# PSUM placement of the folded gate-weight product during weight preparation in a fused attention and mixture-of-experts kernel

A Trainium2 kernel in raw Bass, reviewed for correctness before it was run.

## The reference

~~~python
import numpy as np
import jax
import jax.numpy as jnp
def _softmax(x, axis=-1):
    return jax.nn.softmax(x, axis=axis)
def _gelu(x):
    return jax.nn.gelu(x, approximate=True)
def _silu(x):
    return jax.nn.silu(x)
def _sigmoid(x):
    return jax.nn.sigmoid(x)
def _layernorm(x, axis=-1, eps=1e-05):
    m = jnp.mean(x, axis=axis, keepdims=True)
    v = jnp.var(x, axis=axis, keepdims=True)
    return (x - m) / jnp.sqrt(v + eps)
def _scatter_add(tgt, idx, src, axis=0):
    return tgt.at[idx].add(src)
def _segment_sum(src, seg, n):
    return jax.ops.segment_sum(src, seg, n)
kernel_name = 'mk_seq_preln_d1_jaxref_r8_c82277'
def setup_inputs(seed: int=0):
    np.random.seed(seed)
    _w = jnp.asarray
    def _L0_attn_setup():
        import jax, jax.numpy as jnp
        import numpy as np
        D_ATT_IN = 128
        NUM_HEADS = 16
        D_Q = 64
        D_V = 64
        D_MODEL = 128
        def _trunc_normal(key, shape, std):
            return jax.random.truncated_normal(key, -3.0, 3.0, shape, dtype=jnp.float32) * std
        key = jax.random.key(seed)
        k_x, k_q, k_k, k_v, k_o = jax.random.split(key, 5)
        def init_w(k, out_f, in_f):
            s = np.sqrt(2.0 / (in_f + out_f))
            return _trunc_normal(k, (out_f, in_f), s)
        return {'in_features': jax.random.normal(k_x, (4, 256, D_ATT_IN), dtype=jnp.float32), 'w_q': init_w(k_q, NUM_HEADS * D_Q, D_ATT_IN), 'w_k': init_w(k_k, NUM_HEADS * D_Q, D_ATT_IN), 'w_v': init_w(k_v, NUM_HEADS * D_V, D_ATT_IN), 'w_o': init_w(k_o, D_MODEL, NUM_HEADS * D_V)}
    _L0_attn_in = _L0_attn_setup()
    def _L0_ffn_setup():
        import jax, jax.numpy as jnp
        import numpy as np
        E, K, D, H = (8, 2, 128, 256)
        B, S = (1, 128)
        def _grouped_swiglu(x_sorted, counts, w1, w2, w3):
            if hasattr(jax.lax, 'ragged_dot'):
                gs = counts.astype(jnp.int32)
                h = jax.nn.silu(jax.lax.ragged_dot(x_sorted, w1, gs)) * jax.lax.ragged_dot(x_sorted, w3, gs)
                return jax.lax.ragged_dot(h, w2, gs)
            pos = jnp.arange(x_sorted.shape[0])
            eid = jnp.searchsorted(jnp.cumsum(counts), pos, side='right')
            out = jnp.zeros((x_sorted.shape[0], w2.shape[-1]), x_sorted.dtype)
            for e in range(w1.shape[0]):
                xm = jnp.where((eid == e)[:, None], x_sorted, 0.0)
                he = jax.nn.silu(xm @ w1[e]) * (xm @ w3[e])
                out = out + he @ w2[e]
            return out
        key = jax.random.key(seed)
        k0, k1, k2, k3, k4 = jax.random.split(key, 5)
        sD = 1.0 / np.sqrt(D)
        sH = 1.0 / np.sqrt(H)
        return {'hidden_states': jax.random.normal(k0, (B, S, D), jnp.float32), 'gate_w': jax.random.normal(k1, (E, D), jnp.float32) * sD, 'w1': jax.random.normal(k2, (E, D, H), jnp.float32) * sD, 'w2': jax.random.normal(k3, (E, H, D), jnp.float32) * sH, 'w3': jax.random.normal(k4, (E, D, H), jnp.float32) * sD}
    _L0_ffn_in = _L0_ffn_setup()
    _d = {'L0_attn_in_features': _L0_attn_in['in_features'], 'L0_attn_w_q': _L0_attn_in['w_q'], 'L0_attn_w_k': _L0_attn_in['w_k'], 'L0_attn_w_v': _L0_attn_in['w_v'], 'L0_attn_w_o': _L0_attn_in['w_o'], 'L0_ffn_gate_w': _L0_ffn_in['gate_w'], 'L0_ffn_w1': _L0_ffn_in['w1'], 'L0_ffn_w2': _L0_ffn_in['w2'], 'L0_ffn_w3': _L0_ffn_in['w3']}
    _x0 = _d['L0_attn_in_features']
    _d['L0_attn_in_features'] = jax.random.normal(jax.random.fold_in(jax.random.key(seed), 1), (4, 1024, 128), dtype=_x0.dtype)
    del _x0
    return _d
def reference(L0_attn_in_features, L0_attn_w_q, L0_attn_w_k, L0_attn_w_v, L0_attn_w_o, L0_ffn_gate_w, L0_ffn_w1, L0_ffn_w2, L0_ffn_w3):
    def _L0_attn_ref(in_features, w_q, w_k, w_v, w_o):
        import jax, jax.numpy as jnp
        import numpy as np
        D_ATT_IN = 128
        NUM_HEADS = 16
        D_Q = 64
        D_V = 64
        D_MODEL = 128
        def _trunc_normal(key, shape, std):
            return jax.random.truncated_normal(key, -3.0, 3.0, shape, dtype=jnp.float32) * std
        q = jnp.einsum('oi,bsi->bso', w_q, in_features)
        k = jnp.einsum('oi,bsi->bso', w_k, in_features)
        v = jnp.einsum('oi,bsi->bso', w_v, in_features)
        s = in_features.shape[-2]
        scores = jnp.einsum('bqd,bkd->bqk', q, k) / jnp.sqrt(jnp.asarray(k.shape[-1], q.dtype))
        causal = jnp.tril(jnp.ones((s, s), dtype=bool))
        scores = jnp.where(causal[None, :, :], scores, -jnp.inf)
        att = jax.nn.softmax(scores, axis=-1)
        ctx = jnp.einsum('bqk,bkd->bqd', att, v)
        return jnp.einsum('oi,bsi->bso', w_o, ctx)
    def _L0_ffn_ref(hidden_states, gate_w, w1, w2, w3):
        import jax, jax.numpy as jnp
        import numpy as np
        E, K, D, H = (8, 2, 128, 256)
        B, S = (1, 128)
        def _grouped_swiglu(x_sorted, counts, w1, w2, w3):
            if hasattr(jax.lax, 'ragged_dot'):
                gs = counts.astype(jnp.int32)
                h = jax.nn.silu(jax.lax.ragged_dot(x_sorted, w1, gs)) * jax.lax.ragged_dot(x_sorted, w3, gs)
                return jax.lax.ragged_dot(h, w2, gs)
            pos = jnp.arange(x_sorted.shape[0])
            eid = jnp.searchsorted(jnp.cumsum(counts), pos, side='right')
            out = jnp.zeros((x_sorted.shape[0], w2.shape[-1]), x_sorted.dtype)
            for e in range(w1.shape[0]):
                xm = jnp.where((eid == e)[:, None], x_sorted, 0.0)
                he = jax.nn.silu(xm @ w1[e]) * (xm @ w3[e])
                out = out + he @ w2[e]
            return out
        x = hidden_states.reshape(-1, D)
        N = x.shape[0]
        scores = jax.nn.softmax(x @ gate_w.T, axis=-1)
        top_scores, sel = jax.lax.top_k(scores, K)
        sel_flat = sel.T.reshape(-1)
        scores_flat = top_scores.T.reshape(-1)
        order = jnp.argsort(sel_flat, stable=True)
        tok_sorted = order % N
        scores_sorted = scores_flat[order]
        counts = jnp.bincount(sel_flat, length=E)
        x_sorted = x[tok_sorted]
        y = _grouped_swiglu(x_sorted, counts, w1, w2, w3)
        weighted = y * scores_sorted[:, None]
        out = jnp.zeros((N, D), x.dtype).at[tok_sorted].add(weighted)
        return out.reshape(hidden_states.shape)
    x = L0_attn_in_features
    x = x + _L0_attn_ref(_layernorm(x, axis=-1), L0_attn_w_q, L0_attn_w_k, L0_attn_w_v, L0_attn_w_o)
    x = x + _L0_ffn_ref(_layernorm(x, axis=-1), L0_ffn_gate_w, L0_ffn_w1, L0_ffn_w2, L0_ffn_w3)
    return x
_drawn_inputs = setup_inputs
def setup_inputs(seed=0):
    import zlib
    import numpy as np
    out = dict(_drawn_inputs(seed))
    spreads = {}
    factors = {}
    for name, (base, spread) in spreads.items():
        noise = np.random.default_rng([zlib.crc32(name.encode()), seed]).standard_normal(out[name].shape)
        drawn = base * np.exp(spread * noise) if base else spread * noise
        out[name] = jnp.asarray(drawn.astype(out[name].dtype))
    for name, factor in factors.items():
        out[name] = (out[name] * factor).astype(out[name].dtype)
    return out
~~~

## The kernel before

This version failed with a data race:

~~~text
PsumBankConflict: PSUM bank conflict (core 0): Activation READ(mixed) and the earlier PE WRITE(mixed) both use PSUM bank 6, partitions 0-31, and nothing orders them: the earlier instruction is PE instruction #25 and engine Activation is only synchronized with PE instructions through #22. Two engines may not access one 2048-byte PSUM bank within the same 32-partition quadrant at the same time, reads included and whether or not their bytes overlap (here partitions 0-127 on PE and 0-127 on Activation): the bank is one single-ported RAM per partition and the hardware does not arbitrate. On trn2 the NEFF runs to completion and NRT reports TRAINIUM_NC_ERROR_TYPE_PSUM_COLLISION (NRT_EXEC_COMPLETED_WITH_ERR, code 1004), a colliding read can return corrupted data and a colliding Activation or DVE write is mostly dropped; measured for every pairing of a PE write, an Activation read or write and a DVE read or write in one block, clean across quadrants and across banks. Order the two with a semaphore wait, or put them on different banks. (neuron-cc's scheduler fences such pairs, in a pass concourse does not run; Tile serializes the accesses to each PSUM bank.)
Prior Instruction I-1339 :  PE Matmult out=[dt.float32@mixed_set:[[512, 128], [1, 128]]] in=[dt.float32@identf_set:[[128, 128], [1, 128]], dt.float32@identf_set:[[128, 128], [1, 128]]] start_tensor_calc=True stop_tensor_calc=True tile_size=(128, 128) tile_position=(0, 0) 
[cut]
~~~

Parts that the change does not touch are left out, as marked.

~~~python
from contextlib import ExitStack
import numpy as np
import concourse.bass as bass
from concourse import mybir
P = 128
B, S, D = 4, 1024, 128
E, H, K = 8, 256, 2
F_ATT = 1024
EPS = 1e-5
N_TOK = B * S
QT = S // P
PAIR = 2
NU = PAIR * QT
N_TILES = B * QT
FC = F_ATT // P
GROUPS = [(a, 4) for a in range(0, N_TILES, 4)]
MOST = max(n for _, n in GROUPS)
NG = len(GROUPS)
HEAD, NEXT = 2, 4
ROWS_RING = 16
GROUPS_OF = {a + n: gr for gr, (a, n) in enumerate(GROUPS) for n in range(GROUPS[gr][1])}
ROW = D + 4
VG = D + E
COL_DEST, COL_W = D, D + 1
STRETCH = N_TOK + P
LANES = 8
OUT_LANES = 2 * LANES
MOST_TILES = (K * N_TOK + E * (P - 1)) // P
NT = -(-MOST_TILES // LANES) * LANES
SPARE = NT - K * N_TOK // P
HALF = 4
ROWS_HALF = K * P * sum(n for _, n in GROUPS[:HALF + 1])
NT0 = (ROWS_HALF - E * (P - 1)) // P // LANES * LANES
LISTS = [(0, NT0), (NT0, NT)]
NEAR = 16
SEG = 2 * E
NT1 = NT - NT0
assert (ROWS_HALF + E * (P - 1)) // P - NT0 <= NEAR
N_PARTS = 5
M0 = NT0 // LANES
XS_ROWS = E * STRETCH + SPARE * P
YB_ROWS = K * N_TOK + (E + SPARE) * P
MASK = -3.0e38
IN_RANGE = "counts add up to K * N_TOK, and the expert number of a list entry is clamped to E - 1"
WIDE = H // P * D
SET = 2 * H
LIST0 = 4
RING, AHEAD = 4, 3
FIN = 4
NF = N_TILES // FIN
ZF = 4
CHUNKS = [(0, 2), (4, 2), (8, 2), (12, 2), (16, 8), (18, 2), (22, 4), (28, 2)]
N_EARLY = 5
FETCH_AT = [57, 60, 63, 66, 69]
ADD_AT = [55, 58, 61, 64, 67]
WRITE_AT = [67, 70]
# ... lines 57 to 59 left out
XT_LEAD, TV_LEAD, S_LEAD = 3, 2, 1
STAT1_GROUP, STAT1_EARLY = 4, 12
WARM, WARM_ON = 5, 3
NORM1_LEAD = 4
PV_LAG, X1_LAG, NORM2_LAG = 1, 2, 3
ROUTE_LAG, RANK_LAG, PLACE_LAG = 2, 3, 3
def build(nc, x, w_q, w_k, w_v, w_o, gate_w, w1, w2, w3, out):
    f32, bf16 = mybir.dt.float32, mybir.dt.bfloat16
    i32, u32 = mybir.dt.int32, mybir.dt.uint32
    ALU, ACT, AX = mybir.AluOpType, mybir.ActivationFunctionType, mybir.AxisListType
    ds = bass.ds
    xs = nc.dram_tensor("expert_rows", (XS_ROWS, ROW), f32, kind="Internal").ap()
    yb = nc.dram_tensor("choice_rows", (YB_ROWS, D), f32, kind="Internal").ap()
    ctx = ExitStack()
    with ctx:
        def sb(name, shape, dt=f32):
            return ctx.enter_context(nc.sbuf_tensor(name, shape, dt))
        def pb(name):
            return ctx.enter_context(nc.psum_tensor(name, [P, 512], f32))
        def sem(name):
            return ctx.enter_context(nc.semaphore(name))
        X = sb("X", [P, N_TILES, D])
        W = sb("W", [P, E * SET])
        We = W[:, :].rearrange("p (e c) -> p e c", e=E)
        Wt = sb("Wt", [P, RING, SET])
        w2_sb = sb("w2_sb", [P, E * WIDE])
        A_sb, M_sb = sb("A_sb", [P, P]), sb("M_sb", [P, VG + E])
        gw_sb, gwc = sb("gw_sb", [E, D]), sb("gwc", [E, D])
        gsum, gmean = sb("gsum", [E, 1]), sb("gmean", [E, 1])
# ... lines 89 to 98 left out
        XX = sb("XX", [P, N_TILES, P])
        TL = sb("TL", [P, N_TILES, P + VG])
        first = N_TILES * (P + VG) - 4 * F_ATT
        assert first >= (NU - TV_LEAD) * (P + VG)
        TLf = TL[:, :, :].rearrange("p t c -> p (t c)")
        wq_sb, wk_sb, wo_sb, wv_sb = (TLf[:, first + n * F_ATT:first + (n + 1) * F_ATT] for n in range(4))
        wq_sb, wk_sb, wv_sb = (w.rearrange("p (c d) -> p c d", c=FC) for w in (wq_sb, wk_sb, wv_sb))
        Pr = sb("Pr", [P, 2, S])
        PT = sb("PT", [P, 2, S])
        woT = PT[:, :, :].rearrange("p z c -> p (z c)")[:, 0:FC * VG].rearrange("p (c q) -> p c q", c=FC)
        negmax, rowsum, rinv = (sb(n, [P, N_TILES]) for n in ("negmax", "rowsum", "rinv"))
        bn1, bn2 = sb("bn1", [P, N_TILES, 6]), sb("bn2", [P, N_TILES, 6])
# ... lines 111 to 140 left out
        pS = [ctx.enter_context(nc.psum_tensor(f"scores{i}", [P, 1024], f32)) for i in range(2)]
        pT, (pM, pO) = [pb("turned0"), pb("turned1")], [pb("mixed"), pb("weighed")]
        bank = [pS[0][:, 0:512], pS[0][:, 512:], pS[1][:, 0:512], pS[1][:, 512:], *pT, pM, pO]
        x_head, x_next, x_mid, x_tail = sem("x_head"), sem("x_next"), sem("x_mid"), sem("x_tail")
        wqk_lo_in, wqk_hi_in, wv_in, wo_in, gw_in, w_in = sem("wqk_lo_in"), sem("wqk_hi_in"), sem("wv_in"), sem("wo_in"), sem("gw_in"), sem("w_in")
# ... lines 146 to 169 left out
        N_DESTS = 1 + sum(len(pieces(c)) for c in range(FIN, NF))
        N_CONST, N_PADS, M_TILES = 6, 10 + K * N_DESTS, NT // LANES
# ... lines 172 to 197 left out
        def xx_bank(s):
            return pS[s % 2][:, 512:] if xx_apart(s) else pM[:, :]
        LAST_SLOT = N_TILES - 1 + LANES
        assert PLACE_LAG <= LANES
        FIRST_STORE = N_TILES + 3
# ... lines 203 to 206 left out
        def _(sp):
# ... lines 208 to 213 left out
            wqv, wkv = (w.rearrange("(p c) i -> p c i", p=P) for w in (w_q, w_k))
            for c, arrived in ((0, wqk_lo_in), (FC // 2, wqk_hi_in)):
                sp.dma_start(wq_sb[:, c:c + FC // 2, :], wqv[:, c:c + FC // 2, :]).then_inc(arrived, 16)
                sp.dma_start(wk_sb[:, c:c + FC // 2, :], wkv[:, c:c + FC // 2, :]).then_inc(arrived, 16)
            for b in range(PAIR):
                sp.dma_start(Xv[:, b, HEAD:NEXT, :], xv[:, b, HEAD:NEXT, :]).then_inc(x_next, 16)
# ... lines 220 to 277 left out
            for m in range(FETCH_AT[0] // LANES, M_TILES):
                load(m, between=True)
            for c in range(len(WRITE_AT), N_EARLY):
                write(c)
# ... lines 282 to 287 left out
        def _(pool):
# ... lines 289 to 317 left out
            def routing_constants():
                for k in range(K):
                    D_ = dests[:, :, :, :, k].rearrange("p a h c -> p (a h c)").bitcast(u32)
# ... lines 321 to 326 left out
                nc.gpsimd.iota(iota8[:, :], [[1, E]], base=0, channel_multiplier=0,
                               allow_small_or_imprecise_dtypes=True).then_inc(pads_rdy, 1)
                nc.gpsimd.iota(stretch0[:, :], [[STRETCH, E]], base=0, channel_multiplier=0,
                               allow_small_or_imprecise_dtypes=True).then_inc(pads_rdy, 1)
                nc.gpsimd.iota(iotat[:, :], [[1, NT]], base=0, channel_multiplier=0,
                               allow_small_or_imprecise_dtypes=True).then_inc(pads_rdy, 1)
                nc.gpsimd.memset(zeros[:, :], 0.0).then_inc(pads_rdy, 1)
                nc.gpsimd.memset(cum[:, :], 0.0).then_inc(pads_rdy, 1)
                nc.gpsimd.memset(taken[:, :], 0.0).then_inc(pads_rdy, 1)
                nc.gpsimd.memset(base[:, :], 0.0).then_inc(pads_rdy, 1)
                nc.gpsimd.memset(wcol[:, 0:LIST0].bitcast(f32), 0.0).then_inc(pads_rdy, 1)
                nc.gpsimd.memset(rows[:, :, :, D:ROW], 0.0).then_inc(pads_rdy, 1)
            def scatter(gr, u, k):
                if (u, k) == (GROUPS[gr][0], 0):
                    pool.wait_ge(row_rdy, gr + 1)
                nc.gpsimd.indirect_dma_start(
                    xs, bass.IndirectOffsetOnAxis(ap=slots[:, u, k:k + 1], axis=0),
                    rows[:, u % ROWS_RING, k, :], None).then_inc(scattered[gr], 16)
            def store(r, q):
                pool.wait_ge(y_rdy, r * OUT_LANES + q + 1)
                if not isinstance(r, int):
                    pool.sem_inc(held, 1)
                nc.gpsimd.indirect_dma_start(
                    yb, bass.IndirectOffsetOnAxis(ap=ydest[:, q:q + 1], axis=0),
                    ysb[:, q, :], None).then_inc(y_out[q], 16)
            waiting = []
            pad_constants()
            mask_constants()
            rstd_1(0)
            routing_constants()
            for u0 in range(STAT1_GROUP, STAT1_EARLY, STAT1_GROUP):
                rstd_1(u0)
            for s in range(LAST_SLOT + 1):
                u = s + STAT1_EARLY
                if is_tile(u) and u % STAT1_GROUP == STAT1_GROUP - 1:
                    rstd_1(u - STAT1_GROUP + 1)
                if waiting and is_tile(s):
                    pool.wait_ge(xx_ev, n_xx(s))
                    scatter(*waiting.pop(0))
                if is_tile(s - X1_LAG):
                    rstd_2(s - X1_LAG)
                gr = group_at(s, PLACE_LAG)
                if gr is not None:
                    a, n = GROUPS[gr]
                    waiting += [(gr, v, k) for v in range(a, a + n) for k in range(K)]
                if waiting and is_tile(s):
                    pool.wait_ge(pt_ev, chunks(s + 1))
                    scatter(*waiting.pop(0))
                if waiting and is_tile(s + 1) and blocks(s) > 4:
                    pool.wait_ge(p_rdy, s + 2)
                    scatter(*waiting.pop(0))
                if waiting and s >= N_TILES:
                    pool.wait_ge(sil_rdy, s - N_TILES + 1)
                    scatter(*waiting.pop(0))
                if s >= FIRST_STORE:
                    store(0, s - FIRST_STORE)
                elif waiting and s > N_TILES:
                    pool.wait_ge(g_rdy, s - N_TILES)
                    scatter(*waiting.pop(0))
            for t in range(LAST_SLOT + 1 - FIRST_STORE, NT0):
                store(t // OUT_LANES, t % OUT_LANES)
                if waiting:
                    pool.wait_ge(sil_rdy, t + 4)
                    scatter(*waiting.pop(0))
            with pool.Fori(NT0 // OUT_LANES, NT // OUT_LANES) as r:
                for q in range(OUT_LANES):
                    store(r, q)
            for q in range(NT % OUT_LANES):
                store(NT // OUT_LANES, q)
        @block.tensor
        def _(pe):
            mm = nc.tensor.matmul
            def mixed_read(s):
                if has_tl(s - 1):
                    pe.wait_ge(tl_ev, n_tl(s - 1))
                else:
                    wait(pe, xx_ev, n_xx(s - 1))
                gr = group_at(s - 1, RANK_LAG)
                if gr is not None:
                    pe.wait_ge(place_rdy, gr + 1)
            def transposes(s):
                if xx_apart(s):
                    wait(pe, xx_ev, n_xx(s - 2))
                else:
                    mixed_read(s)
                to = xx_bank(s)
                u = s + XT_LEAD
                pe.wait_ge(xn_rdy, u + 1)
                nc.tensor.transpose(to[:, 0:P], xn[:, u % 4, :], identf[:, :]).then_inc(xx_mm, 1)
            def scores(u):
                pe.wait_ge(tl_ev, n_tl(u - TV_LEAD))
                k0, w = keys_of(u)[0], blocks(u) * P
                for c in range(0, w, 512):
                    n = min(512, w - c) // P
                    first = k0 + PAIR * (c // P)
                    keys = XX[:, first:first + PAIR * (n - 1) + 1:PAIR, :]
                    mm(pS[u % 2][:, c:c + n * P], TL[:, u, 0:P], keys, start=True, stop=c + 512 < w)
                mm(pS[u % 2][:, w - P:w], identb[:, :], maskb[:, :], start=False, stop=True).then_inc(s_mm, 1)
            def projections(s):
                if xx_apart(s):
                    pe.wait_ge(xx_ev, n_xx(s))
                    mixed_read(s)
                else:
                    pe.wait_ge(xx_ev, n_xx(s))
                    if not has_xx(s):
                        mixed_read(s)
                u = s + TV_LEAD
                mm(pM[:, 0:P], A_sb[:, :], XX[:, u, :], start=True, stop=True)
                mm(pM[:, P:P + VG + E], XX[:, u, :], M_sb[:, :], start=True, stop=True).then_inc(tl_mm, 1)
            def turn(u):
                pe.wait_ge(p_rdy, u + 1)
                for c in range(chunks(u + 1) - chunks(u)):
                    n = chunks(u) + c
                    wait(pe, pt_ev, n - 1)
                    for kt in range(4 * c, min(4 * c + 4, blocks(u))):
                        i = nc.tensor.transpose(pT[n % 2][:, kt % 4 * P:(kt % 4 + 1) * P],
                                                Pr[:, u % 2, kt * P:(kt + 1) * P], identf[:, :])
                    i.then_inc(pt_mm, 1)
            def ranks(gr):
                a, n = GROUPS[gr]
                pe.wait_ge(chosen_rdy, gr + 1)
                wait(pe, seen_rdy, gr)
                pe.wait_ge(tl_ev, n_tl(a + n - 1 + RANK_LAG))
                R_ = pM[:, 0:n * E].rearrange("p (a e) -> p a e", a=n)
                if gr in (HALF, NG - 1):
                    pe.wait_ge(seen_rdy, gr + 1)
                    mm(pM[:, n * E:(n + 1) * E], onesb[:, :], seen[:, gr + 1, :], start=True, stop=True)
                mm(R_, onesb[:, :], seen[:, gr:gr + 1, :].to_broadcast([P, n, E]), start=True, stop=False)
                for b in range(n - 1):
                    mm(R_[:, b + 1:, :], onesb[:, :], chosen[:, a + b:a + b + 1, :].to_broadcast([P, n - 1 - b, E]),
                       start=False, stop=False)
                mm(R_, before[:, :], chosen[:, a:a + n, :], start=False, stop=True).then_inc(rank_mm, 1)
            def weigh(u):
                pe.wait_ge(pt_ev, chunks(u + 1))
                wait(pe, logit_rdy, u)
                for kt in range(blocks(u)):
                    i = mm(pO[:, 0:VG], PT[:, u % 2, kt * P:(kt + 1) * P], TL[:, keys_of(u)[0] + PAIR * kt, P:],
                           start=kt == 0, stop=kt == blocks(u) - 1)
                i.then_inc(pv_mm, 1)
            pe.wait_ge(ident_rdy, 1)
            for _ in range(WARM):
                mm(pM[:, 0:P], identf[:, :], identf[:, :], start=True, stop=True)
            pe.wait_ge(gwc_rdy, 1)
            nc.tensor.transpose(pO[:, 0:E], gwc[:, :], identf[0:E, 0:E]).then_inc(gwT_mm, 1)
            pe.wait_ge(wo_in, 16)
            wo_c = wo_sb.rearrange("p (q c) -> p c q", c=FC)
            for c in range(FC):
                nc.tensor.transpose(pT[c // 4][:, c % 4 * P:(c % 4 + 1) * P], wo_c[:, c, :],
                                    identf[:, :]).then_inc(woT_mm, 1)
            pe.wait_ge(gwT_rdy, 1)
            for c in range(FC):
                i = mm(pM[:, 2 * P + c * E:2 * P + (c + 1) * E], wo_c[:, c, :], M_sb[:, VG:], start=True, stop=True)
            i.then_inc(wg_mm, 1)
            for _ in range(WARM_ON):
                mm(pM[:, 0:P], identf[:, :], identf[:, :], start=True, stop=True)
            pe.wait_ge(wv_in, 16)
            pe.wait_ge(woT_lo_rdy, 1)
            pe.wait_ge(wg_rdy, 1)
            for c in range(FC):
                if c == FC // 2:
                    pe.wait_ge(woT_hi_rdy, 1)
                i = mm(pS[1][:, 0:VG], wv_sb[:, c, :], woT[:, c, :], start=c == 0, stop=c == FC - 1)
            i.then_inc(M_mm, 1)
            transposes(-XT_LEAD)
            pe.wait_ge(wqk_lo_in, 32)
            for c in range(FC):
                if c == FC // 2:
                    pe.wait_ge(wqk_hi_in, 32)
                i = mm(pS[0][:, 0:P], wq_sb[:, c, :], wk_sb[:, c, :], start=c == 0, stop=c == FC - 1)
            i.then_inc(A_mm, 1)
            transposes(1 - XT_LEAD)
            pe.wait_ge(A_rdy, 1)
            pe.wait_ge(M_rdy, 1)
            pe.wait_ge(consts, N_CONST)
            def turn_x(m, j):
                pe.wait_ge(xt_in[j], 16 * (m + 1))
                nc.tensor.transpose(bank[j % 2][:, 0:P], xt[:, j, 0:D], identf[:, :]).then_inc(xT_mm, 1)
            def up(m, j):
                t = m * LANES + j
                pe.wait_ge(xT_rdy, t + 1)
                pe.wait_ge(Wt_rdy, t + 1)
                for c in range(2 * H // P):
                    i = mm(bank[2 + j % RING][:, c * P:(c + 1) * P], Wt[:, j % RING, c * P:(c + 1) * P],
                           xT[:, j % 2, :], start=True, stop=True)
                i.then_inc(h_mm, 1)
            def down(m, j, w):
                t = m * LANES + j
                pe.wait_ge(g_rdy, t + 1)
                if not isinstance(m, int) or m > 0:
                    pe.wait_ge(y_rdy, t - 1)
                else:
                    wait(pe, y_rdy, t)
                    if t == 0:
                        pe.wait_ge(logit_rdy, N_TILES)
                for c in range(H // P):
                    i = mm(product_bank(m, j)[:, 0:D], g[:, j % RING, c * P:(c + 1) * P],
                           w2_sb[:, ds(w + c * D, D)],
                           start=c == 0, stop=c == H // P - 1)
                i.then_inc(y_mm, 1)
            def weights_of(m):
                _, w = nc.values_load_multi_w_load_instructions(
                    wcol[0:1, ds(m * LANES, LIST0 + LANES)], engines=[pe.engine], min_val=0,
                    max_val=(E - 1) * WIDE, skip_runtime_bounds_check_because=IN_RANGE)
                return w
            def step(m, j, w):
                static, t = isinstance(m, int), m * LANES + j
                m_is_0 = static and m == 0
                up(m, j)
                if m_is_0 and has_xx(N_TILES + j):
                    transposes(N_TILES + j)
                if not static or t + 2 < NT:
                    turn_x(m + (j + 2) // LANES, (j + 2) % LANES)
                if not static or t >= 2:
                    down(m + (j - 2) // LANES, (j - 2) % LANES, w[LIST0 + j - 2])
                if m_is_0 and has_tl(N_TILES + j):
                    projections(N_TILES + j)
                if m_is_0 and group_at(N_TILES + j, RANK_LAG) is not None:
                    ranks(group_at(N_TILES + j, RANK_LAG))
            for s in range(1 - XT_LEAD, N_TILES):
                if s > 1 - XT_LEAD:
                    transposes(s)
                if is_tile(s + S_LEAD):
                    scores(s + S_LEAD)
                if has_tl(s):
                    projections(s)
                if is_tile(s):
                    turn(s)
                if group_at(s, RANK_LAG) is not None:
                    ranks(group_at(s, RANK_LAG))
                if is_tile(s - PV_LAG):
                    weigh(s - PV_LAG)
            pe.wait_ge(list_rdy, 1)
            w = weights_of(0)
            weigh(N_TILES - 1)
            pe.wait_ge(w_in, 48)
            turn_x(0, 0)
            turn_x(0, 1)
            for j in range(LANES):
                step(0, j, w)
            pe.wait_ge(place_rdy, NG)
            w = weights_of(1)
            for j in range(LANES):
                step(1, j, w)
            with pe.Fori(2, M0) as m:
                w = weights_of(m)
                for j in range(LANES):
                    step(m, j, w)
            pe.wait_ge(list_rdy, 2)
            with pe.Fori(M0, M_TILES - 1) as m:
                w = weights_of(m)
                for j in range(LANES):
                    step(m, j, w)
            w = weights_of(M_TILES - 1)
            for j in range(LANES):
                step(M_TILES - 1, j, w)
            for j in range(LANES - 2, LANES):
                down(M_TILES - 1, j, w[LIST0 + j])
        @block.scalar
        def _(act):
            copy = nc.scalar.activation
            act.dma_start(gw_sb[:, :], gate_w).then_inc(gw_in, 16)
            def out_xx(s):
                act.wait_ge(xx_mm, n_xx(s))
                copy(XX[:, s + XT_LEAD, :], xx_bank(s)[:, 0:P], ACT.Copy).then_inc(xx_ev, 1)
            def out_tl(s):
                u = s + TV_LEAD
                act.wait_ge(tl_mm, n_tl(s))
                copy(TL[:, u, :], pM[:, 0:P + VG], ACT.Copy)
                act.wait_ge(sd1_rdy, u // STAT1_GROUP + 1)
                copy(xg[:, u, :], pM[:, P + VG:P + VG + E], ACT.Copy, scale=sd1[:, u:u + 1]).then_inc(tl_ev, 1)
            def out_pt(u):
                for c in range(chunks(u + 1) - chunks(u)):
                    n = chunks(u) + c
                    w = (min(4 * c + 4, blocks(u)) - 4 * c) * P
                    act.wait_ge(pt_mm, n + 1)
                    copy(PT[:, u % 2, 4 * c * P:4 * c * P + w], pT[n % 2][:, 0:w], ACT.Copy).then_inc(pt_ev, 1)
            def exps(u):
                w = blocks(u) * P
                act.wait_ge(max_rdy, u + 1)
                copy(Pr[:, u % 2, 0:w], pS[u % 2][:, 0:w], ACT.Exp, bias=negmax[:, u:u + 1], scale=1.0,
                     accum_out=rowsum[:, u:u + 1]).then_inc(p_rdy, 1)
            def weights_of(m, n):
                _, w = nc.values_load_multi_w_load_instructions(
                    wcol[0:1, ds(m * LANES + AHEAD + LIST0, n)], engines=[act.engine], min_val=0,
                    max_val=(E - 1) * WIDE, skip_runtime_bounds_check_because=IN_RANGE)
                return w
            def stage(m, j, w):
                copy(Wt[:, j % RING, :], W[:, ds(w * (SET // WIDE), SET)], ACT.Copy).then_inc(Wt_rdy, 1)
            def silu(m, j):
                act.wait_ge(h_mm, m * LANES + j + 1)
                copy(sil[:, j % RING, :], bank[2 + j % RING][:, 0:H], ACT.Silu).then_inc(sil_rdy, 1)
            def exp_logits(gr):
                a, n = GROUPS[gr]
                act.wait_ge(dlog_rdy, gr + 1)
                copy(elog[:, a:a + n, :], dlog[:, a:a + n, :], ACT.Exp).then_inc(elog_rdy, 1)
            for s in range(-XT_LEAD, LAST_SLOT + 1):
                if s == N_TILES:
                    act.wait_ge(list_rdy, 1)
                    act.wait_ge(w_in, 48)
                    _, w = nc.values_load_multi_w_load_instructions(
                        wcol[0:1, LIST0:LIST0 + AHEAD + LANES], engines=[act.engine], min_val=0,
                        max_val=(E - 1) * WIDE, skip_runtime_bounds_check_because=IN_RANGE)
                    for j in range(AHEAD):
                        stage(0, j, w[j])
                if s >= N_TILES:
                    silu(0, s - N_TILES)
                if s == -XT_LEAD:
                    act.wait_ge(woT_mm, FC)
                    copy(woT[:, FC // 2:, 0:P], pT[1][:, :].rearrange("p (c q) -> p c q", q=P),
                         ACT.Copy).then_inc(woT_hi_rdy, 1)
                    act.wait_ge(wg_mm, 1)
                    copy(woT[:, :, P:], pM[:, 2 * P:2 * P + FC * E].rearrange("p (c e) -> p c e", e=E),
                         ACT.Copy).then_inc(wg_rdy, 1)
                    act.wait_ge(M_mm, 1)
                    copy(M_sb[:, 0:VG], pS[1][:, 0:VG], ACT.Copy).then_inc(M_rdy, 1)
                if has_xx(s):
                    out_xx(s)
                if s == -XT_LEAD:
                    act.wait_ge(A_mm, 1)
                    copy(A_sb[:, :], pS[0][:, 0:P], ACT.Copy, scale=float(F_ATT) ** -0.5).then_inc(A_rdy, 1)
                if s >= N_TILES:
                    stage(*divmod(s - N_TILES + AHEAD, LANES), w[s - N_TILES + AHEAD])
                if has_tl(s):
                    out_tl(s)
                if is_tile(s):
                    out_pt(s)
                if is_tile(s + S_LEAD):
                    exps(s + S_LEAD)
                if group_at(s, PLACE_LAG) is not None:
                    exp_logits(group_at(s, PLACE_LAG))
            with act.Fori(1, M0 - 1) as m:
                w = weights_of(m, LANES)
                for j in range(LANES):
                    silu(m, j)
                    stage(m + (j + AHEAD) // LANES, (j + AHEAD) % LANES, w[j])
            act.wait_ge(list_rdy, 2)
            with act.Fori(M0 - 1, M_TILES - 1) as m:
                w = weights_of(m, LANES)
                for j in range(LANES):
                    silu(m, j)
                    stage(m + (j + AHEAD) // LANES, (j + AHEAD) % LANES, w[j])
            w = weights_of(M_TILES - 1, LANES - AHEAD)
            for j in range(LANES):
                silu(M_TILES - 1, j)
                if j + AHEAD < LANES:
                    stage(M_TILES - 1, j + AHEAD, w[j])
            for c in range(N_EARLY, NF):
                act.wait_ge(sum1, c + 1)
                for n, z in pieces(c):
                    act.dma_start(ov[:, n:n + z, :], X[:, n:n + z, :]).then_inc(out_done, 16)
        @block.vector
        def _(dve):
            v = nc.vector
            def stats1(u):
                v.bn_stats(bn1[:, u, :], X[:, token_tile(u), :]).then_inc(bn1_rdy, 1)
            def aggregate1(u):
                dve.wait_ge(bn1_rdy, u + 1)
                v.bn_aggr(mv1[:, u, :], bn1[:, u, :]).then_inc(mv1_rdy, 1)
            def variance1(u0):
                t = slice(u0, u0 + STAT1_GROUP)
                dve.wait_ge(mv1_rdy, u0 + STAT1_GROUP)
                v.tensor_scalar(ve1[:, t], mv1[:, t, 1], EPS, None, ALU.add).then_inc(ve1_rdy, 1)
            def norm1(u):
                dve.wait_ge(rstd1_rdy, u // STAT1_GROUP + 1)
                wait(dve, xx_mm, n_xx(u - 4 - XT_LEAD) if u >= 4 else 0)
                v.tensor_scalar(xn[:, u % 4, :], X[:, token_tile(u), :], mv1[:, u, 0:1], rstd1[:, u:u + 1],
                                ALU.subtract, ALU.mult).then_inc(xn_rdy, 1)
            def spread1(u0):
                t = slice(u0, u0 + STAT1_GROUP)
                dve.wait_ge(rstd1_rdy, u0 // STAT1_GROUP + 1)
                v.tensor_tensor(sd1[:, t], ve1[:, t], rstd1[:, t], ALU.mult).then_inc(sd1_rdy, 1)
            def maximum(u):
                dve.wait_ge(s_mm, u + 1)
                v.tensor_reduce(negmax[:, u:u + 1], pS[u % 2][:, 0:blocks(u) * P], AX.X, ALU.max,
                                negate=True).then_inc(max_rdy, 1)
            def inverse(u):
                dve.wait_ge(p_rdy, u + 1)
                v.reciprocal(rinv[:, u:u + 1], rowsum[:, u:u + 1]).then_inc(rinv_rdy, 1)
            def attend(u):
                dve.wait_ge(rinv_rdy, u + 1)
                dve.wait_ge(pv_mm, u + 1)
                v.scalar_tensor_tensor(out=X[:, token_tile(u), :], in0=pO[:, 0:D], scalar=rinv[:, u:u + 1],
                                       in1=X[:, token_tile(u), :], op0=ALU.mult, op1=ALU.add).then_inc(x1_rdy, 1)
            def gate(u):
                v.scalar_tensor_tensor(out=logit[:, u, :], in0=pO[:, P:VG], scalar=rinv[:, u:u + 1],
                                       in1=xg[:, u, :], op0=ALU.mult, op1=ALU.add).then_inc(logit_rdy, 1)
            def stats2(u):
                dve.wait_ge(x1_rdy, u + 1)
                v.bn_stats(bn2[:, u, :], X[:, token_tile(u), :]).then_inc(bn2_rdy, 1)
            def aggregate2(u):
                dve.wait_ge(bn2_rdy, u + 1)
                v.bn_aggr(mv2[:, u, :], bn2[:, u, :]).then_inc(mv2_rdy, 1)
            def variance2(u):
                dve.wait_ge(mv2_rdy, u + 1)
                v.tensor_scalar(ve2[:, u:u + 1], mv2[:, u, 1:2], EPS, None, ALU.add).then_inc(ve2_rdy, 1)
            def norm2(u):
                dve.wait_ge(rstd2_rdy, u + 1)
                gr = GROUPS_OF.get(u - ROWS_RING)
                if gr is not None and u - ROWS_RING == GROUPS[gr][0]:
                    dve.wait_ge(scattered[gr], 16 * K * GROUPS[gr][1])
                v.tensor_scalar(rows[:, u % ROWS_RING, :, 0:D],
                                X[:, token_tile(u):token_tile(u) + 1, :].to_broadcast([P, K, D]),
                                mv2[:, u, 0:1], rstd2[:, u:u + 1], ALU.subtract, ALU.mult).then_inc(x2_rdy, 1)
            def top_values(u):
                dve.wait_ge(logit_rdy, u + 1)
                v.max(top[:, u, :], logit[:, u, :]).then_inc(top_rdy, 1)
            def top_experts(u):
                dve.wait_ge(top_rdy, u + 1)
                v.max_index(topi[:, u, :], top[:, u, :], logit[:, u, :]).then_inc(topi_rdy, 1)
            def route(gr):
                a, n = GROUPS[gr]
                t = slice(a, a + n)
                dve.wait_ge(topi_rdy, a + n)
                v.tensor_tensor(hot[:, t, :, :], topi[:, t, 0:K].unsqueeze(3).to_broadcast([P, n, K, E]),
                                iota8[:, :].unsqueeze(1).unsqueeze(1).to_broadcast([P, n, K, E]),
                                ALU.is_equal).then_inc(hot_rdy, 1)
                v.tensor_tensor(dtop[:, t, :], top[:, t, :], top[:, t, 0:1].to_broadcast([P, n, 8]),
                                ALU.subtract).then_inc(dtop_rdy, 1)
                dve.wait_ge(hot_rdy, gr + 1)
                v.tensor_tensor(chosen[:, t, :], hot[:, t, 0, :], hot[:, t, 1, :], ALU.add).then_inc(chosen_rdy, 1)
                dve.wait_ge(chosen_rdy, gr + 1)
                with nc.allow_low_precision("counts of at most 4"):
                    v.tensor_reduce(newc[:, gr, :], chosen[:, t, :].rearrange("p a e -> p e a"), AX.X,
                                    ALU.add).then_inc(newc_rdy, 1)
                dve.wait_ge(newc_rdy, gr + 1)
                v.tensor_tensor(seen[:, gr + 1, :], seen[:, gr, :], newc[:, gr, :], ALU.add).then_inc(seen_rdy, 1)
            def spread(gr):
                a, n = GROUPS[gr]
                t = slice(a, a + n)
                dve.wait_ge(rstd2_rdy, a + n)
                dve.wait_ge(dtop_rdy, gr + 1)
                v.tensor_tensor(dlog[:, t, :], dtop[:, t, :], rstd2[:, t].unsqueeze(2).to_broadcast([P, n, 8]),
                                ALU.mult).then_inc(dlog_rdy, 1)
            def places(gr):
                a, n = GROUPS[gr]
                dve.wait_ge(rank_mm, gr + 1)
                if gr in (HALF, NG - 1):
                    link(v.tensor_copy(cnt[:, gr // (NG - 1), :], pM[0:1, n * E:(n + 1) * E]))
                v.tensor_tensor(place[:, a:a + n, :], pM[:, 0:n * E].rearrange("p (a e) -> p a e", a=n),
                                stretch0[:, :].unsqueeze(1).to_broadcast([P, n, E]), ALU.add).then_inc(place_rdy, 1)
            def place_rows(gr):
                a, n = GROUPS[gr]
                t = slice(a, a + n)
                r = slice(a % ROWS_RING, a % ROWS_RING + n)
                dve.wait_ge(place_rdy, gr + 1)
                v.tensor_tensor(picked[:, gr % 2, 0:n, :, :], hot[:, t, :, :],
                                place[:, t, :].unsqueeze(2).to_broadcast([P, n, K, E]),
                                ALU.mult).then_inc(picked_rdy, 1)
                dve.wait_ge(elog_rdy, gr + 1)
                v.tensor_reduce(esum[:, t], elog[:, t, :], AX.X, ALU.add).then_inc(esum_rdy, 1)
                for h in range(PAIR):
                    i0 = a % NU // PAIR
                    v.tensor_copy(rows[:, r.start + h:r.stop:PAIR, :, COL_DEST].bitcast(u32),
                                  dests[:, a // NU, h, i0:i0 + n // PAIR, :].bitcast(u32))
                dve.wait_ge(esum_rdy, gr + 1)
                v.reciprocal(einv[:, t], esum[:, t]).then_inc(einv_rdy, 1)
                dve.wait_ge(picked_rdy, gr + 1)
# ... lines 784 to 892 left out
            dve.wait_ge(gwT_mm, 1)
            v.tensor_copy(M_sb[:, VG:], pO[:, 0:E]).then_inc(gwT_rdy, 1)
            dve.wait_ge(woT_mm, FC // 2)
            v.tensor_copy(woT[:, 0:FC // 2, 0:P], pT[0][:, :].rearrange("p (c q) -> p c q", q=P)).then_inc(woT_lo_rdy, 1)
            dve.wait_ge(x_head, 32)
            statistics(0)
# ... lines 899 to 982 left out
_INS = ["L0_attn_in_features", "L0_attn_w_q", "L0_attn_w_k", "L0_attn_w_v", "L0_attn_w_o",
        "L0_ffn_gate_w", "L0_ffn_w1", "L0_ffn_w2", "L0_ffn_w3"]
_OUT = (B, S, D)
def kernel(**inputs):
# ... lines 987 to 990 left out
    for name in _INS:
        a = np.ascontiguousarray(inputs[name])
        arrays[name] = a
        args.append(nc.dram_tensor(name, a.shape, mybir.dt.from_np(a.dtype), kind="ExternalInput").ap())
    out = nc.dram_tensor("out", _OUT, mybir.dt.float32, kind="ExternalOutput").ap()
# ... lines 996 to 999 left out
~~~

## The change

Before the attention loop the kernel folds the output weights with the centred gate weights, so that router logits fall out of the same matmuls as the attention output. The tensor engine forms this product in eight chunks of eight columns, and the scalar engine copies it into `woT[:, :, P:]`. The revision places the product in the upper bank of `pS[0]` instead of `pM`. The warm-up matmuls that follow keep `pM` to themselves, and the array stays busy while the copy runs.

~~~diff
--- before.py
+++ after.py
@@ -474,9 +474,9 @@
                 nc.tensor.transpose(pT[c // 4][:, c % 4 * P:(c % 4 + 1) * P], wo_c[:, c, :],
                                     identf[:, :]).then_inc(woT_mm, 1)
             pe.wait_ge(gwT_rdy, 1)
             for c in range(FC):
-                i = mm(pM[:, 2 * P + c * E:2 * P + (c + 1) * E], wo_c[:, c, :], M_sb[:, VG:], start=True, stop=True)
+                i = mm(pS[0][:, 512 + c * E:512 + (c + 1) * E], wo_c[:, c, :], M_sb[:, VG:], start=True, stop=True)
             i.then_inc(wg_mm, 1)
             for _ in range(WARM_ON):
                 mm(pM[:, 0:P], identf[:, :], identf[:, :], start=True, stop=True)
             pe.wait_ge(wv_in, 16)
@@ -634,9 +634,9 @@
                     act.wait_ge(woT_mm, FC)
                     copy(woT[:, FC // 2:, 0:P], pT[1][:, :].rearrange("p (c q) -> p c q", q=P),
                          ACT.Copy).then_inc(woT_hi_rdy, 1)
                     act.wait_ge(wg_mm, 1)
-                    copy(woT[:, :, P:], pM[:, 2 * P:2 * P + FC * E].rearrange("p (c e) -> p c e", e=E),
+                    copy(woT[:, :, P:], pS[0][:, 512:512 + FC * E].rearrange("p (c e) -> p c e", e=E),
                          ACT.Copy).then_inc(wg_rdy, 1)
                     act.wait_ge(M_mm, 1)
                     copy(M_sb[:, 0:VG], pS[1][:, 0:VG], ACT.Copy).then_inc(M_rdy, 1)
                 if has_xx(s):
~~~

## The check

The check is the build for the chip, then a run in the instruction-level simulator with its race detector on. The run must end, and the outputs must be finite and agree with the reference within bounds. The ways it can end:

A. it passes
B. a data race: two accesses to the same memory (SBUF, PSUM or DRAM) that nothing orders, a PSUM bank conflict among them
C. a semaphore race: a wait that different increments can meet, or an increment or clear that is not ordered with a wait and can change what the wait sees
D. deadlock or hang: instructions wait on each other for ever, whether the build finds the cycle, the simulator stops, or the run times out
E. NaN or inf turns up in an output or on the way
F. wrong values: finite, but they differ from the reference by more than the check allows
G. a read of memory that was never written or still holds another tile's data, or an access out of bounds
H. the build refuses the kernel: no space, an operand or instruction that the hardware rules do not allow, or a check of the builder such as low-precision accumulation
I. the chip stops the program with an error

## The review, before the run

**The reported conflict.** Tensor-engine instructions count up as 5 `WARM` matmuls, 1 gate transpose, 8 `woT` transposes and 8 gate products, which ends at #22. The `WARM_ON` matmuls are #23 to #25. The scalar copy waits only on `wg_mm`, so it is ordered through #22 while #25 writes the same bank 6. This matches the message exactly. After the change the copy reads `pS[0][:, 512:512 + FC * E]`. Each `pS` tensor is two banks and `pM` is bank 6, as the message confirms, so the copy reads bank 1 and `WARM_ON` stays in bank 6.

**Bank 1, the place that deserves the least trust.**
- Writer: the eight `mm(pS[0][:, 512 + c * E:...])`, with `wg_mm` raised on the last. Reader: the scalar copy after `act.wait_ge(wg_mm, 1)`.
- The next possible writer is `transposes(1 - XT_LEAD)`, that is s = -2. Python gives -2 % 2 = 0, so `xx_bank` may return `pS[0][:, 512:]`. The definition of `xx_apart` is not shown, so this must hold either way.
- The tensor engine passes `pe.wait_ge(wg_rdy, 1)` before the M product, hence before both early transposes. The copy itself raises `wg_rdy`. Bank 1 is therefore free whichever bank `xx_bank` picks.
- `transposes(-3)` has -3 % 2 = 1 and lands in `pS[1]`'s upper bank or in `pM`, never in bank 1.

**Neighbouring banks in the same window.**
- `woT` transposes: banks 4 and 5. Vector reads `pT[0]` and scalar reads `pT[1]`; `woT_lo_rdy` and `woT_hi_rdy` are waited before `turn` writes them.
- M product: bank 2, read after `M_mm`; `M_rdy` is waited before the main loop.
- A product: bank 0, read after `A_mm`. The s = -2 transpose beside that read goes to bank 1 or 6, so there is no clash. `A_rdy` precedes `scores`.
- Gate transpose: bank 7, released by `gwT_rdy`.
- `WARM_ON` leaves junk in `pM`; later projections overwrite it with `start=True` before any reader's semaphore rises.

**Accumulation bits.** Each of the eight products uses `start=True`. The Trainium skill's PSUM page says this clears written-bits over the bank and leaves data alone, so earlier columns survive. Nothing accumulates across the chunks.

**Shapes and initialisation.** FC * E = 64 columns, 512 to 575, inside a 1024-wide tensor. Each 8-column write stays in one bank. `rearrange("p (c e) -> p c e", e=E)` gives [128, 8, 8], matching `woT[:, :, P:]` since VG - P = 8. All 64 columns are written before the read.

**Deadlock.** No wait or increment moved. The scalar engine waits for `woT_mm`, then `wg_mm`, then `M_mm`. The tensor engine produces the first two before waiting for `wg_rdy`, and `M_mm` after. There is no cycle.

**Later reuse of `pS`.**
- The apart transpose at slot s is evacuated by `out_xx(s)`, which precedes `out_tl(s)` on the scalar engine. `scores(s + 2)` waits `tl_ev >= n_tl(s)`.
- `pM` across slots is guarded by `mixed_read`, including `place_rdy` for the vector read.
- `weigh` waits `logit_rdy` before reusing `pO`.
- `scores` opens each chunk with `start=True` and adds the mask with `start=False` in the same last block.

**Storage overlays.** `woT` inside `PT` is overwritten only after `pt_mm`, which follows the M product in tensor-engine order. The weights inside `TL` are overwritten after `tl_mm`, likewise behind A and M.

**Residual doubt.** The earlier run stopped almost at once, so everything after set-up is unproven by it. Parts of the vector code, `xx_apart` and `product_bank` are not visible. The visible later code shows consistent guards, and the change leaves it alone.

Chances: A 0.83, B 0.07, C 0.02, D 0.02, E 0.01, F 0.02, G 0.01, H 0.01, I 0.01.

Forecast: A

## The result

The version deadlocked.

~~~text
DeadlockException: Deadlock detected!
simulate(): machine quiescent with 42 timeline(s) still parked — deadlock:
  core 0 I-2090: parked on DeviceAcquire { device: Engine { engine: PE, component: WAIT_STAGE }, role: OTHER, parts: DeviceParts { mask: 65535, mode: 0 } }
  core 0 I-2090: parked on SemWait { wait: SyncWait { sync_type: semaphore, id: 139, ant_name: Some("xn_rdy"), wait_mode: sem_ge_imm, wait_value: Some(33), wait_reg: None }, receive_overhead_ns: 29 }
  core 0 I-2092: parked on DeviceAcquire { device: Engine { engine: PE, component: WAIT_STAGE }, role: OTHER, parts: DeviceParts { mask: 65535, mode: 0 } }
  core 0 I-2093: parked on DeviceAcquire { device: Engine { engine: PE, component: WAIT_STAGE }, role: OTHER, parts: DeviceParts { mask: 65535, mode: 0 } }
  core 0 I-2094: parked on DeviceAcquire { device: Engine { engine: PE, component: WAIT_STAGE }, role: OTHER, parts: DeviceParts { mask: 65535, mode: 0 } }
  core 0 I-2096: parked on DeviceAcquire { device: Engine { engine: PE, component: WAIT_STAGE }, role: OTHER, parts: DeviceParts { mask: 65535, mode: 0 } }
  core 0 I-3665: parked on SemWait { wait: SyncWait { sync_type: semaphore, id: 142, ant_name: Some("tl_mm"), wait_mode: sem_ge_imm, wait_value: Some(32), wait_reg: None }, receive_overhead_ns: 8 }
  core 0 I-3667: parked on DeviceAcquire { device: Engine { engine: Activation, component: WAIT_STAGE }, role: OTHER, parts: DeviceParts { mask: 65535, mode: 0 } }
  core 0 I-3669: parked on DeviceAcquire { device: Engine { engine: Activation, component: WAIT_STAGE }, role: OTHER, parts: DeviceParts { mask: 65535, mode: 0 } }
  core 0 I-3671: parked on DeviceAcquire { device: Engine { engine: Activation, component: WAIT_STAGE }, role: OTHER, parts: DeviceParts { mask: 65535, mode: 0 } }
  core 0 I-3673: parked on DeviceAcquire { device: Engine { engine: Activation, component: WAIT_STAGE }, role: OTHER, parts: DeviceParts { mask: 65535, mode: 0 } }
  core 0 I-3675: parked on DeviceAcquire { device: Engine { engine: Activation, component: WAIT_STAGE }, role: OTHER, parts: DeviceParts { mask: 65535, mode: 0 } }
  core 0 I-3677: parked on DeviceAcquire { device: Engine { engine: Activation, component: WAIT_STAGE }, role: OTHER, parts: DeviceParts { mask: 65535, mode: 0 } }
  core 0 I-3679: parked on DeviceAcquire { device: Engine { engine: Activation, component: WAIT_STAGE }, role: OTHER, parts: DeviceParts { mask: 65535, mode: 0 } }
  core 0 I-3681: parked on DeviceAcquire { device: Engine { engine: Activation, component: WAIT_STAGE }, role: OTHER, parts: DeviceParts { mask: 65535, mode: 0 } }
[cut]
~~~

## The repair

A later version passed the same check. Against the failing version:

~~~diff
--- before.py
+++ after.py
@@ -537,19 +537,19 @@
                 if not static or t + 2 < NT:
                     turn_x(m + (j + 2) // LANES, (j + 2) % LANES)
                 if not static or t >= 2:
                     down(m + (j - 2) // LANES, (j - 2) % LANES, w[LIST0 + j - 2])
                 if m_is_0 and has_tl(N_TILES + j):
                     projections(N_TILES + j)
                 if m_is_0 and group_at(N_TILES + j, RANK_LAG) is not None:
                     ranks(group_at(N_TILES + j, RANK_LAG))
             for s in range(1 - XT_LEAD, N_TILES):
-                if s > 1 - XT_LEAD:
+                if s > 1 - XT_LEAD and has_xx(s):
                     transposes(s)
                 if is_tile(s + S_LEAD):
                     scores(s + S_LEAD)
                 if has_tl(s):
                     projections(s)
                 if is_tile(s):
                     turn(s)
                 if group_at(s, RANK_LAG) is not None:
                     ranks(group_at(s, RANK_LAG))
~~~

## Why

The fault is not in the lines that changed. It is a call with no upper guard in the tensor engine's main loop, present before the change as well:

`for s in range(1 - XT_LEAD, N_TILES):`
`    if s > 1 - XT_LEAD:`
`        transposes(s)`

`N_TILES` is B * QT = 4 * 8 = 32 and `XT_LEAD` is 3. The loop runs s from -2 to 31, and the condition lets through -1 to 31. Inside `transposes`, `u = s + XT_LEAD`, so the calls ask for tiles 2 to 34. Tiles 0 and 1 come from `transposes(-XT_LEAD)` and `transposes(1 - XT_LEAD)` before the loop. The last real tile, 31, is reached at s = 28.

At s = 29, u is 32, and `pe.wait_ge(xn_rdy, u + 1)` waits for 33. The vector engine raises `xn_rdy` once per `norm1(u)`. The array `bn1`, from which the mean that `norm1` reads is aggregated, has one entry per tile, so 32 increments is the expected total. The calls of `norm1` are in left-out lines, but the tool agrees: I-2090 is parked on `xn_rdy` with `wait_value: Some(33)`.

The scalar engine's park follows from this. On the tensor engine, slot 29 runs in the order `transposes(29)`, `scores(30)`, `projections(29)`. `projections(29)` serves u = 31, the last tile. Counting one `tl_mm` increment per tile from u = 0, it gives the 32nd. It stands behind the wait that cannot end.

The scalar engine guards its side with `if has_xx(s): out_xx(s)`. In slot 29 it goes on to `out_tl(29)` and waits for `tl_mm` at 32, which is what I-3665 shows. So the scalar engine waits for the tensor engine, and the tensor engine waits for an increment that no instruction makes. This is a wait beyond the last increment, not a circle of engines.

The repair changes the condition to `if s > 1 - XT_LEAD and has_xx(s):`. The definition of `has_xx` is left out. It is the same test that guards `out_xx` on the scalar engine and `transposes(N_TILES + j)` in `step`, so producer and consumer now follow one predicate. The surplus calls are no longer emitted, and `projections(29)` can be reached. This cures the fault rather than silencing the check: the removed calls served no tile, and the later version passed. The repair contains no other line.

The earlier version had the same loop, but its bank conflict ended the run first. Moving the gate product to `pS[0]` uncovered the deadlock and did not cause it. The repair keeps that placement, and the passing run found no fault in it.

The rest of the parked list is cut, so the vector engine's exact stopping point is not shown.

## On a chip

On a chip this would hang too, because the tensor engine's semaphore wait asks for a 33rd increment that no instruction makes. This rests on the printed code, on the tool's message and on the Trainium skill's page on debugging hangs, which lists unsatisfiable semaphore waits among the causes and describes the execution timeout that ends them; no chip run is shown.

## The review in hindsight

The review forecast A and missed the fault. "No wait or increment moved" and "There is no cycle" are both true; the step that failed is taking them to rule out a hang. The deadlock paragraph checked only set-up semaphores and took the main loop's waits as satisfiable. It noted that "everything after set-up is unproven", yet wrote that "the visible later code shows consistent guards".

They were not consistent. The tensor loop guards `scores`, `projections`, `turn`, `ranks` and `weigh`, each with a tile, `has_tl` or group test. Only `transposes(s)` has no upper test. The matching copy on the scalar engine is under `if has_xx(s):`, and `step` also writes `has_xx(N_TILES + j)` before the call. Putting s = 29 into `u = s + XT_LEAD` gives tile 32, where the last tile is 31, and a wait for 33. All these lines are printed.

The trace of the reported conflict, and the argument that `wg_rdy` frees bank 1 before any early transpose, were right; the repaired version keeps that placement and passes.

## What to carry to other kernels

When a fix removes an early failure, treat all code behind it as never run, and count waits there over every trip, the last ones above all. In a loop that runs ahead by a lead, put the final trip into the index and compare the wait value with the total number of increments. Compare the guard on each producer call with the guard on its consumer in the other engine's loop: a call guarded in one place and bare in another deserves a count. A deadlock needs no cycle; one wait above the last increment is enough.
